# Macaron layer: gated feed-forward stages around causal rotary attention

A Trainium2 kernel in raw Bass, and a series of changes to it. Each change is traced through the code, then its result is given.

A feed-forward stage writes its output and a transposed normalized copy `xnt`, which `attention_stage` reads for 4 batches of 8 head pairs. Each pair is one `body` of 16 steps, one per head and query tile, and in it the tensor engine interleaves scores, transposes and context of the current pair with the q, k and v projections of the next. Operands are split into a high and a low part by the scalar, pool and vector engines, and `passes` lists three of the four combinations to multiply. The sync queue reloads raw weights and moves rotated halves between partitions with `shift`. Counting semaphores, some raised beforehand by a credit, are what orders the engines.

## The inputs

The reference program's inputs, by name, type and shape:

~~~text
L0_attn_x: float32 [4, 1024, 256]
L0_attn_Wq: float32 [256, 2048]
L0_attn_Wk: float32 [256, 2048]
L0_attn_Wv: float32 [256, 2048]
L0_attn_Wo: float32 [2048, 256]
L0_ffn_gate_up_proj: float32 [4, 256, 512]
L0_ffn_down_proj: float32 [4, 256, 256]
~~~

## The kernel

This version passes the check below. Parts that the changes do not touch are left out, as marked.

~~~python
from contextlib import ExitStack
import concourse.bass as bass
import numpy as np
from concourse import mybir
ALU = mybir.AluOpType
ACT = mybir.ActivationFunctionType
AX = mybir.AxisListType
F32 = mybir.dt.float32
F32R = mybir.dt.float32r
P = 128
B, S, D = 4, 1024, 256
H, HD = 16, 128
E, I = 4, 256
EPS = 1e-5
NEG = -1e30
KT = D // P
CH = 512
NCH = S // CH
NT = S // P
PAIRS = H // 2
NPAIR = B * PAIRS
HALF = HD // 2
CTX_LO_DONE_CREDIT = 1
EXP_DONE_CREDIT = 3
INNER_DONE_CREDIT = 2
INNER_LO_CREDIT = 2
OUT_ADDED_CREDIT = 1
OUT_FILLED_CREDIT = 1
P_TURNED_CREDIT = 3
PT_LO_DONE_CREDIT = 2
STORED_CREDIT = 16
XNT_STORED_CREDIT = 32
Y_ADDED_CREDIT = 2
Y_DONE_CREDIT = 2
def passes(hi_a, lo_a, hi_b, lo_b):
    return (hi_a, hi_b), (hi_a, lo_b), (lo_a, hi_b)
def f(ap):
    return ap.bitcast(F32)
def ffn_stage(nc, tag, src, dst, gate_up, down, ident, xnt):
    post = xnt is not None
    with ExitStack() as ctx:
        def sb(name, shape, dt=F32):
            return ctx.enter_context(nc.sbuf_tensor(tag + name, shape, dt))
        def ps(name, shape):
            return ctx.enter_context(nc.psum_tensor(tag + name, shape, F32))
        def signal(name):
            return ctx.enter_context(nc.semaphore(tag + name))
# ... lines 48 to 111 left out
        def _(sp):
            sp.sem_inc(stored, STORED_CREDIT)
            if post:
                sp.sem_inc(xnt_stored, XNT_STORED_CREDIT)
            sp.dma_start(x_in[:, :, :, :], src[0].rearrange("(c p e) d -> p c e d", c=NCH, e=E)).then_inc(x_loaded, 16)
            sp.dma_start(idn[:, :], ident).then_inc(id_in, 16)
            for e in range(E):
                sp.dma_start(gu_raw[:, e], gate_up[e].rearrange("(k p) n -> p k n", p=P)).then_inc(w_in[e], 16)
                sp.dma_start(dn_raw[:, e], down[e].rearrange("(k p) n -> p k n", p=P)).then_inc(w_in[e], 16)
            def batch(k, last):
                if not last:
                    sp.wait_ge(res_copied, k + 1)
                    sp.sem_inc(sp_own, 1)
                    sp.dma_start(x_in[:, :, :, :], src[k + 1].rearrange("(c p e) d -> p c e d", c=NCH, e=E)).then_inc(x_loaded, 16)
                sp.wait_ge(y_added, E * k + E + Y_ADDED_CREDIT)
                sp.sem_inc(sp_own, 1)
                sp.dma_start(dst[k].rearrange("(c p e) d -> p c e d", c=NCH, e=E), x_out[:, :, :, :]).then_inc(stored, 16)
                if post:
                    sp.wait_ge(turned_lo, groups * k + (8 if last else 12))
                    sp.sem_inc(sp_own, 1)
                    sp.dma_start(xnt[k, 0], f(xo_hi[:, :, :])).then_inc(xnt_stored, 16)
                    sp.dma_start(xnt[k, 1], f(xo_lo[:, :, :])).then_inc(xnt_stored, 16)
            with sp.Fori(0, B - 1) as k:
                batch(k, False)
            batch(B - 1, True)
            sp.wait_ge(stored, 16 * B + STORED_CREDIT)
            if post:
                sp.wait_ge(xnt_stored, 32 * B + XNT_STORED_CREDIT)
        @block.gpsimd
        def _(pool):
            pool.sem_inc(inner_lo, INNER_LO_CREDIT)
            pool.memset(mhalf[:, :], -0.5).then_inc(half_set, 1)
            pool.wait_ge(half_set, 1)
            def root(n, slot):
                pool.wait_ge(var_done, n + 1)
                pool.tensor_tensor(rstd[:, slot], var[:, slot], mhalf[:, :], ALU.pow).then_inc(rstd_done, 1)
            def batch(k, last):
                for e in range(E):
                    pool.wait_ge(inner_hi, E * k + e + 1)
                    pool.wait_ge(y_done, E * k + e - 1 + Y_DONE_CREDIT)
                    pool.tensor_tensor(in_lo[:, e % 2].rearrange("p a b -> p (a b)"), inner[:, e % 2],
                                       f(in_hi[:, e % 2].rearrange("p a b -> p (a b)")), ALU.subtract).then_inc(inner_lo, 1)
                    if e == 0 and not last:
                        root(norms * k + 1, 0)
                if post:
                    root(norms * k + (1 if last else 2), 1)
            root(0, 0)
            with pool.Fori(0, B - 1) as k:
                batch(k, False)
            batch(B - 1, True)
        @block.scalar
        def _(act):
            for e in range(E):
                act.wait_ge(w_in[e], 32)
                act.activation(gu_hi[:, e], gu_raw[:, e], ACT.Copy).then_inc(w_hi, 1)
                act.activation(dn_hi[:, e], dn_raw[:, e], ACT.Copy).then_inc(w_hi, 1)
            def turn_hi(g0, out):
                for g in range(4):
                    act.wait_ge(turned, g0 + g + 1)
                    act.activation(out(g), ps_t[:, g % 2], ACT.Copy).then_inc(turned_hi, 1)
            def batch(k, last):
                def sigmoid(e):
                    act.wait_ge(gu_done, E * k + e + 1)
                    act.wait_ge(inner_done, E * k + e - 1 + INNER_DONE_CREDIT)
                    act.activation(sig[:, e % 2], ps_g[:, e % 2], ACT.Sigmoid).then_inc(sigmoid_done, 1)
                def half(e):
                    act.wait_ge(y_done, E * k + e - 1 + Y_DONE_CREDIT)
                    act.wait_ge(inner_done, E * k + e + 1 + INNER_DONE_CREDIT)
                    act.activation(in_hi[:, e % 2].rearrange("p a b -> p (a b)"), inner[:, e % 2],
                                   ACT.Copy).then_inc(inner_hi, 1)
                sigmoid(0)
                for e in range(1, E):
                    sigmoid(e)
                    half(e - 1)
                half(E - 1)
                if not last:
                    turn_hi(groups * k + 4, lambda g: xt_part(xt_hi, g))
                if post:
                    act.wait_ge(xnt_stored, 32 * k + XNT_STORED_CREDIT)
                    turn_hi(groups * k + (4 if last else 8), lambda g: xo_part(xo_hi, g))
            turn_hi(0, lambda g: xt_part(xt_hi, g))
            with act.Fori(0, B - 1) as k:
                batch(k, False)
            batch(B - 1, True)
        @block.vector
        def _(dve):
# ... lines 198 to 240 left out
            def batch(k, last):
                silu(k, 0)
                if not last:
                    dve.wait_ge(x_loaded, 16 * k + 32)
                    norm_stats(x_in, norms * k + 1, 0)
                silu(k, 1)
                add_y(k, 0)
                if not last:
                    norm_apply(x_in, xn, norms * k + 1, 0)
                silu(k, 2)
                add_y(k, 1)
                silu(k, 3)
                add_y(k, 2)
                if not last:
                    turn_lo(groups * k + 4, lambda g: xt_part(xt_hi, g), lambda g: xt_part(xt_lo, g))
                add_y(k, 3)
                if not last:
                    dve.wait_ge(y_added, E * k + E + Y_ADDED_CREDIT)
                    keep_residual(k + 1)
                if post:
                    n = norms * k + (1 if last else 2)
                    dve.wait_ge(y_added, E * k + E + Y_ADDED_CREDIT)
                    norm_stats(x_out, n, 1)
                    norm_apply(x_out, xn_out, n, 1)
                    dve.wait_ge(xnt_stored, 32 * k + XNT_STORED_CREDIT)
                    turn_lo(groups * k + (4 if last else 8), lambda g: xo_part(xo_hi, g), lambda g: xo_part(xo_lo, g))
# ... lines 267 to 278 left out
        def _(pe):
            pe.sem_inc(y_done, Y_DONE_CREDIT)
            def turn_in(n, g0):
                pe.wait_ge(xn_done, 8 * n + 8)
                for g in range(4):
                    if not (isinstance(g0, int) and g0 + g < 2):
                        pe.wait_ge(turned_lo, g0 + g - 1)
                    for j in range(4):
# ... lines 287 to 321 left out
            def batch(k, last):
                pe.wait_ge(turned_lo, groups * k + 4)
                gate_up_of(k, 0)
                gate_up_of(k, 1)
                down_of(k, 0)
                gate_up_of(k, 2)
                down_of(k, 1)
                gate_up_of(k, 3)
                down_of(k, 2)
                if not last:
                    turn_in(norms * k + 1, groups * k + 4)
                down_of(k, 3)
                if post:
                    turn_out(norms * k + (1 if last else 2), groups * k + (4 if last else 8))
            pe.wait_ge(id_in, 16)
            turn_in(0, 0)
            pe.wait_ge(w_lo, 2 * E)
            with pe.Fori(0, B - 1) as k:
                batch(k, False)
            batch(B - 1, True)
STEPS = 2 * NT
def chunks(s):
    h, i = divmod(s, NT)
    first = 12 * h + (i if i < 4 else 4 + 2 * (i - 4))
    return [(first + c, c, min(CH, P * (i + 1) - CH * c)) for c in range(i // 4 + 1)]
NCHUNK = sum(len(chunks(s)) for s in range(STEPS))
QK_ORDER = [("q", 0), ("q", 1), ("k", 0), ("k", 1), ("q", 2), ("q", 3), ("k", 2), ("k", 3)]
QKV_ORDER = QK_ORDER + [("v", 0), ("v", 1), ("v", 2), ("v", 3)]
QKV_FILLS = dict(zip((2, 3, 4, 5, 6, 7, 10, 11, 12, 13, 14, 15), QKV_ORDER))
OUT_FILLS = {0: 0, 1: 1, 4: 2, 5: 3, 8: 4, 9: 5, 12: 6, 13: 7}
FILLS = []
for _s in range(STEPS):
    if _s in QKV_FILLS:
        FILLS.append(QKV_FILLS[_s])
    if _s in OUT_FILLS:
        FILLS.append(("o", OUT_FILLS[_s]))
WEIGHTS = [(1, "v"), (6, "o"), (8, "q"), (12, "k")]
W_INDEX = {w: n for n, (_, w) in enumerate(WEIGHTS)}
W_FIRST = ["q", "k", "v", "q", "k"]
W_BEFORE = len(W_FIRST)
QK_SPLITS = [(0, 0, 1, 0, 0), (1, 0, 1, 1, 0), (3, 0, 1, 0, 1), (6, 0, 1, 1, 1),
             (8, 1, 0, 0, 0), (9, 1, 0, 1, 0), (13, 1, 0, 0, 1), (14, 1, 0, 1, 1)]
QK_BEFORE = 4
RDEN_BEFORE = 1
def bank(kind, idx, m):
    if isinstance(m, int) and m == 0:
        return idx % 2
    return FILLS.index((kind, idx)) % 2
def attention_stage(nc, src, dst, xnt, wq, wk, wv, wo, rope, mask, ident):
    with ExitStack() as ctx:
        def sb(name, shape, dt=F32):
            return ctx.enter_context(nc.sbuf_tensor(name, shape, dt))
        def ps(name, shape):
            return ctx.enter_context(nc.psum_tensor(name, shape, F32))
        def signal(name):
            return ctx.enter_context(nc.semaphore(name))
        raw = {w: sb(f"raw_{w}", [P, KT, 2 * HD]) for w in "qkvo"}
        w_hi = {w: sb(f"w_hi_{w}", [P, KT, 2 * HD], F32R) for w in "qkvo"}
        w_lo = {w: sb(f"w_lo_{w}", [P, KT, 2 * HD], F32R) for w in "qkvo"}
        xt_hi = sb("xt_hi", [P, KT, S], F32R)
# ... lines 382 to 409 left out
        const_in = signal("const_in")
        raw_in = {w: signal(f"raw_in_{w}") for w in "qkvo"}
        q_scaled = signal("q_scaled")
        w_hi_done = signal("w_hi_done")
        w_lo_done = signal("w_lo_done")
        xt_in = [signal(f"xt_in{half}") for half in range(2)]
        x_in = [signal(f"x_in{c}") for c in range(2)]
# ... lines 417 to 425 left out
        qk_hi_done = signal("qk_hi_done")
        qk_lo_done = signal("qk_lo_done")
        v_raw_done = signal("v_raw_done")
        v_hi_done = signal("v_hi_done")
        v_lo_done = signal("v_lo_done")
        scored = signal("scored")
        part_done = signal("part_done")
# ... lines 433 to 435 left out
        pt_hi_done = signal("pt_hi_done")
        pt_lo_done = signal("pt_lo_done")
        pv_done = signal("pv_done")
        ctx_hi_done = signal("ctx_hi_done")
        ctx_lo_done = signal("ctx_lo_done")
        den_summed = signal("den_summed")
        rden_done = signal("rden_done")
# ... lines 443 to 451 left out
        def weight_view(t, w):
            return t[:, :, :].rearrange("p k (two f) -> p k two f", two=2) if w in "qk" else t[:, :, :]
        def raw_view(w):
            return raw[w][:, :, :].rearrange("p k (f two) -> p k two f", two=2) if w in "qk" else raw[w][:, :, :]
        block = ctx.enter_context(nc.Block())
        @block.sync
        def _(sp):
            w_dram = {"q": wq, "k": wk, "v": wv}
            def load_raw(w, pair):
                if w == "o":
                    view = wo[bass.ds(pair * 2 * HD, 2 * HD), :].rearrange("(h p) d -> p h d", p=P)
                else:
                    view = w_dram[w][:, bass.ds(pair * 2 * HD, 2 * HD)].rearrange("(k p) n -> p k n", p=P)
                sp.dma_start(raw[w][:, :, :], view).then_inc(raw_in[w], 16)
            def load_xt(batch):
                for half in range(2):
                    toks = slice(CH * half, CH * half + CH)
                    sp.dma_start(f(xt_hi[:, :, toks]), xnt[batch, 0][:, :, toks]).then_inc(xt_in[half], 16)
                    sp.dma_start(f(xt_lo[:, :, toks]), xnt[batch, 1][:, :, toks]).then_inc(xt_in[half], 16)
            def shift(m, g):
                sp.wait_ge(rot_done, 8 * m + 2 * g + 2)
                sp.sem_inc(sp_own, 1)
                kind, cols = g % 2, slice(CH * (g // 2), CH * (g // 2) + CH)
                sp.dma_start(qk_raw[HALF:P, kind, 1, cols], qk_raw[HALF:P, kind, 0, cols]).then_inc(parted, 16)
                sp.dma_start(qk_raw[0:HALF, kind, 1, cols], rot2[HALF:P, g % 2]).then_inc(shifted[g], 16)
                sp.wait_ge(parted, 16 * (4 * m + g + 1))
                sp.sem_inc(sp_own, 1)
                sp.dma_start(qk_raw[HALF:P, kind, 0, cols], rot2[0:HALF, g % 2]).then_inc(shifted[g], 16)
            def rows(t, b, c):
                return t[b].rearrange("(t p) d -> p t d", p=P)[:, 4 * c:4 * c + 4]
            def turn_over_x(n, b, c, store):
                sp.wait_ge(out_added, 8 * n + 2 * c + 2 + OUT_ADDED_CREDIT)
                sp.sem_inc(sp_own, 1)
                if store:
                    sp.dma_start(rows(dst, b - 1, c), x[:, 4 * c:4 * c + 4]).then_inc(x_out[c], 16)
                    sp.wait_ge(x_out[c], 16 * b)
                    sp.sem_inc(sp_own, 1)
                sp.dma_start(x[:, 4 * c:4 * c + 4], rows(src, b, c)).then_inc(x_in[c], 16)
            def body(n, b, p, kind, store=True):
                def next_raw(w, at):
                    sp.wait_ge(w_lo_done, W_BEFORE + 4 * n + W_INDEX[w] + 1)
                    sp.sem_inc(sp_own, 1)
                    load_raw(w, (p + at) % PAIRS)
                if kind == "last":
                    sp.wait_ge(v_filled, 4 * n + 4)
                    sp.sem_inc(sp_own, 1)
                    load_xt((b + 1) % B)
                next_raw("v", 2)
                if kind == "first":
                    turn_over_x(n, b, 0, store)
                shift(n + 1, 0)
                if kind == "first":
                    turn_over_x(n, b, 1, store)
                shift(n + 1, 1)
                next_raw("o", 1)
                shift(n + 1, 2)
                next_raw("q", 3)
                shift(n + 1, 3)
                next_raw("k", 3)
            def batch(b, store):
                body(b * PAIRS, b, 0, "first", store)
                with sp.Fori(1, PAIRS - 1) as p:
                    body(b * PAIRS + p, b, p, "middle")
                body(b * PAIRS + PAIRS - 1, b, PAIRS - 1, "last")
            load_xt(0)
            for w in "qkv":
                load_raw(w, 0)
            sp.dma_start(cs[:, :, :, :], rope).then_inc(const_in, 16)
            sp.dma_start(msk[:, :], mask).then_inc(const_in, 16)
            sp.dma_start(idn[:, :], ident).then_inc(const_in, 16)
            load_raw("o", 0)
            for n, w in enumerate(W_FIRST[:3]):
                sp.wait_ge(w_lo_done, n + 1)
                load_raw(w, 1)
            for g in range(4):
                shift(0, g)
            for n, w in enumerate(W_FIRST[3:]):
                sp.wait_ge(w_lo_done, 3 + n + 1)
                load_raw(w, 2)
            batch(0, False)
            with sp.Fori(1, B) as b:
                batch(b, True)
            for c in range(2):
                sp.wait_ge(out_added, 8 * NPAIR + 2 * c + 2 + OUT_ADDED_CREDIT)
                sp.dma_start(rows(dst, B - 1, c), x[:, 4 * c:4 * c + 4]).then_inc(x_out[c], 16)
            for c in range(2):
                sp.wait_ge(x_out[c], 16 * B)
            for w in "qkvo":
                sp.wait_ge(raw_in[w], 16 * (NPAIR + {"q": 3, "k": 3, "v": 2, "o": 1}[w]))
        @block.gpsimd
        def _(pool):
            def weight_lo(w, count, used, n_used):
                pool.wait_ge(w_hi_done, count)
                if used is not None:
                    pool.wait_ge(used, n_used)
                pool.tensor_tensor(weight_view(w_lo[w], w), raw_view(w), weight_view(f(w_hi[w][:, :, :]), w),
                                   ALU.subtract).then_inc(w_lo_done, 1)
            def rotate(m, idx):
                g = idx // 2
                kind, t = "qk".index(QK_ORDER[idx][0]), QK_ORDER[idx][1]
                cols = slice(256 * t, 256 * t + 256)
                pool.wait_ge(prod_done, 8 * m + idx + 1)
                if idx % 2 == 0 and not isinstance(m, int):
                    pool.wait_ge(qk_lo_done, QK_BEFORE + 8 * (m - 1) + g + 1)
                if idx % 2 == 0:
                    before = 32 * (m + 1) if g >= 2 else 32 * m
                    if not (isinstance(before, int) and before == 0):
                        pool.wait_ge(shifted[(g + 2) % 4], before)
                pool.tensor_tensor(qk_raw[:, kind, 0, cols], prod_a[:, idx % 2, 0], prod_a[:, idx % 2, 1], ALU.subtract)
                pool.tensor_tensor(rot2[:, g % 2, 256 * (t % 2):256 * (t % 2) + 256], prod_b[:, idx % 2, 0],
                                   prod_b[:, idx % 2, 1], ALU.add).then_inc(rot_done, 1)
            def qk_low(count, h, kind, half):
                toks = slice(CH * half, CH * half + CH)
                pool.wait_ge(qk_hi_done, count)
                pool.tensor_tensor(qk_lo[:, kind, h, toks], qk_raw[:, kind, h, toks], f(qk_hi[:, kind, h, toks]),
                                   ALU.subtract).then_inc(qk_lo_done, 1)
            def v_low(m, h):
                pool.wait_ge(v_hi_done, 2 * m + h + 1)
                cols = slice(HD * h, HD * h + HD)
                pool.tensor_tensor(v_lo[:, :, cols], v_raw[:, :, cols], f(v_hi[:, :, cols]),
                                   ALU.subtract).then_inc(v_lo_done, 1)
            def body(n, b, kind_of_body):
                for s in range(STEPS):
                    for j, (step, _, h, kind, half) in enumerate(QK_SPLITS):
                        if step == s:
                            qk_low(QK_BEFORE + 8 * n + j + 1, h, kind, half)
                    if s in QKV_FILLS and QKV_FILLS[s][0] != "v":
                        rotate(n + 1, QK_ORDER.index(QKV_FILLS[s]))
                    if s == 2:
                        v_low(n, 0)
                    if s == 5:
                        v_low(n, 1)
                    for idx, (step, w) in enumerate(WEIGHTS):
                        if step == s:
                            used, count = {"v": (v_filled, 4 * n + 4), "o": (out_filled, 8 * n + 4 + OUT_FILLED_CREDIT),
                                           "q": (qk_filled, 8 * n + 14), "k": (qk_filled, 8 * n + 16)}[w]
                            weight_lo(w, W_BEFORE + 4 * n + idx + 1, used, count)
            pool.memset(f(pt_hi[1][:, :, :]), 0.0).then_inc(zeroed, 1)
            pool.memset(f(v_lo[:, :, HD:]), 0.0).then_inc(zeroed, 1)
            for n, w in enumerate(W_FIRST):
                if n == 3:
                    for idx in range(8):
                        rotate(0, idx)
                    for j in range(4):
                        qk_low(j + 1, 0, j % 2, j // 2)
                weight_lo(w, n + 1, qk_filled if n >= 3 else None, 8)
            batches(pool, body)
        @block.scalar
        def _(act):
# ... lines 601 to 604 left out
            def qk_high(m, h, kind, half, n_scored):
# ... lines 606 to 608 left out
                act.wait_ge(shifted[g], 32 * (m + 1))
                if n_scored is not None:
                    act.wait_ge(scored, n_scored)
                act.activation(qk_hi[:, kind, h, toks], qk_raw[:, kind, h, toks], ACT.Copy).then_inc(qk_hi_done, 1)
# ... lines 613 to 617 left out
            def exps(n, s, slot_used=True):
                act.wait_ge(max_done, STEPS * n + s + 1)
                if slot_used:
                    before = chunks(s - 2)[-1][0] if s >= 2 else chunks(s - 2 + STEPS)[-1][0] - NCHUNK
                    act.wait_ge(p_turned, NCHUNK * n + before + 1 + P_TURNED_CREDIT)
                h, i = divmod(s, NT)
                for ci, c, k in chunks(s):
                    act.activation(probs[:, s % 2, CH * c:CH * c + k], ps_s[:, ci % 3, 0:k], ACT.Exp,
                                   bias=neg_max[:, s % 4:s % 4 + 1],
                                   accum_out=den[:, h, i, c:c + 1]).then_inc(exp_done, 1)
            def pt_high(n, s, ci, c, k):
                i = s % NT
                act.wait_ge(p_turned, NCHUNK * n + ci + 1 + P_TURNED_CREDIT)
                act.activation(pt_hi[i // 4][:, 4 * c:4 * c + k // P, P * (i % 4):P * (i % 4) + P],
                               ps_t[:, ci % 2, 0:k].rearrange("p (j q) -> p j q", q=P), ACT.Copy).then_inc(pt_hi_done, 1)
# ... lines 633 to 636 left out
            def body(n, b, kind_of_body):
                for s in range(STEPS):
                    if s in QKV_FILLS and QKV_FILLS[s][0] == "v":
                        if QKV_FILLS[s][1] == 0:
                            act.wait_ge(v_lo_done, 2 * n + 2)
                        v_copy(n + 1, QKV_FILLS[s][1])
                    m, nxt = (n, s + 1) if s + 1 < STEPS else (n + 1, 0)
                    if len(chunks(nxt)) == 1:
                        exps(m, nxt)
                    for ci, c, k in chunks(s):
                        pt_high(n, s, ci, c, k)
                    if len(chunks(nxt)) > 1:
                        exps(m, nxt)
                    if s % 4 == 3:
                        ctx_high(n, s // 4)
                    for step, w in WEIGHTS:
                        if step == s:
                            if w == "q":
                                act.wait_ge(q_scaled, n + 3)
                            else:
                                act.wait_ge(raw_in[w], 16 * n + {"v": 32, "o": 16, "k": 48}[w])
                            used, count = {"v": (v_filled, 4 * n + 4), "o": (out_filled, 8 * n + 4 + OUT_FILLED_CREDIT),
                                           "q": (qk_filled, 8 * n + 14), "k": (qk_filled, 8 * n + 16)}[w]
                            act.wait_ge(used, count)
                            act.activation(weight_view(w_hi[w], w), raw_view(w), ACT.Copy).then_inc(w_hi_done, 1)
                    for step, ahead, h, kind, half in QK_SPLITS:
                        if step == s:
                            qk_high(n + ahead, h, kind, half, NCHUNK * n + (NCHUNK // 2 if ahead else 1))
                    if s == 2:
                        v_high(n, 0, p_turned, NCHUNK * n + 1 + P_TURNED_CREDIT)
                    if s == 5:
                        v_high(n, 1, pv_done, 4 * n + 1)
            act.sem_inc(exp_done, EXP_DONE_CREDIT)
            for n, w in enumerate(W_FIRST):
                if n == 3:
                    for idx in range(4):
# ... lines 673 to 678 left out
                else:
                    act.wait_ge(raw_in[w], 16 + 16 * (n // 3))
                act.activation(weight_view(w_hi[w], w), raw_view(w), ACT.Copy).then_inc(w_hi_done, 1)
            exps(0, 0, False)
            batches(act, body)
            ctx_high(NPAIR, 0)
        @block.vector
        def _(dve):
            def scale_q(m):
                dve.wait_ge(raw_in["q"], 16 * (m + 1))
                dve.tensor_scalar(raw["q"][:, :, :], raw["q"][:, :, :], float(1.0 / np.sqrt(HD)), None,
                                  ALU.mult).then_inc(q_scaled, 1)
            def products(m, idx):
                kind, t = QK_ORDER[idx]
                pair = ps_f[:, bank(kind, t, m)].rearrange("p (a n) -> p a n", a=2)
                dve.wait_ge(qk_filled, 8 * m + idx + 1)
                before = 8 * m + idx - 1
                if not (isinstance(before, int) and before <= 0):
                    dve.wait_ge(rot_done, before)
                dve.tensor_tensor(prod_a[:, idx % 2], pair, cs[:, t], ALU.mult)
# ... lines 699 to 703 left out
            def part_maxima(n, s, which):
                i = s % NT
                ci, c, k = chunks(s)[which]
                at = which
                dve.wait_ge(scored, NCHUNK * n + ci + 1)
                if c == i // 4:
                    dve.sem_inc(dve_own, 1)
# ... lines 711 to 719 left out
                if c == i // 4:
                    dve.wait_ge(part_done, (parts[STEPS] * n if not isinstance(n, int) else 0) + parts[s] + at)
                    dve.tensor_reduce(neg_max[:, s % 4:s % 4 + 1], part_max[:, s % 2, 0:at], AX.X, ALU.max,
                                      negate=True).then_inc(max_done, 1)
            def pt_low(n, s, ci, c, k):
                i = s % NT
                at = (slice(4 * c, 4 * c + k // P), slice(P * (i % 4), P * (i % 4) + P))
                dve.wait_ge(pt_hi_done, NCHUNK * n + ci + 1)
                dve.tensor_tensor(pt_lo[i // 4][:, at[0], at[1]], ps_t[:, ci % 2, 0:k].rearrange("p (j q) -> p j q", q=P),
                                  f(pt_hi[i // 4][:, at[0], at[1]]), ALU.subtract).then_inc(pt_lo_done, 1)
            def ctx_low(n, k):
                dve.wait_ge(ctx_hi_done, 4 * n + k + 1)
                dve.tensor_tensor(ctx_lo[:, :], ps_c[:, :], f(ctx_hi[:, :]), ALU.subtract).then_inc(ctx_lo_done, 1)
            def reciprocal(n, r):
                h, c = divmod(r, 2)
                blocks = slice(4 * c, 4 * c + 4)
                dve.wait_ge(exp_done, NCHUNK * n + chunks(NT * h + 4 * c + 3)[-1][0] + 1 + EXP_DONE_CREDIT)
                if c:
                    dve.tensor_tensor(den_sum[:, h, blocks], den[:, h, blocks, 0], den[:, h, blocks, 1],
                                      ALU.add).then_inc(den_summed, 1)
                    dve.wait_ge(den_summed, 2 * n + h + 1)
                    dve.reciprocal(rden[:, h, blocks], den_sum[:, h, blocks]).then_inc(rden_done, 1)
                else:
                    dve.reciprocal(rden[:, h, blocks], den[:, h, blocks, 0]).then_inc(rden_done, 1)
            def add_out(n, w, kind):
                h = 1 if w < 4 else 0
                dve.wait_ge(out_filled, 8 * n + w + 1 + OUT_FILLED_CREDIT)
                for u in range(2):
                    t = 4 * (w // 2 % 2) + 2 * (w % 2) + u
                    last = dve.scalar_tensor_tensor(out=x[:, t], in0=ps_f[:, bank("o", w, n), D * u:D * u + D],
                                                    scalar=rden[:, h, t:t + 1], in1=x[:, t], op0=ALU.mult, op1=ALU.add)
                last.then_inc(out_added, 1)
            def body(n, b, kind_of_body):
                for s in range(STEPS):
                    m, nxt = (n, s + 1) if s + 1 < STEPS else (n + 1, 0)
                    if s == 7:
                        scale_q(n + 2)
                    part_maxima(m, nxt, 0)
                    if s in QKV_FILLS and QKV_FILLS[s][0] != "v":
                        products(n + 1, QK_ORDER.index(QKV_FILLS[s]))
                    work = chunks(s)
                    pt_low(n, s, *work[0])
                    if len(chunks(nxt)) > 1:
                        part_maxima(m, nxt, 1)
                    if len(work) > 1:
                        pt_low(n, s, *work[1])
                    if s in OUT_FILLS:
                        w = OUT_FILLS[s]
                        if w % 2 == 0:
                            dve.wait_ge(rden_done, 4 * n + w // 2 - 1 + RDEN_BEFORE)
                        if kind_of_body == "first" and w in (4, 6):
                            dve.wait_ge(x_in[w // 2 - 2], 16 * b + 16)
                        add_out(n, w, kind_of_body)
                    if s in (4, 8, 12, 15):
                        reciprocal(n, {4: 0, 8: 1, 12: 2, 15: 3}[s])
                    if s % 4 == 3:
                        ctx_low(n, s // 4)
            for t in (pt_lo[1][:, :, :], v_hi[:, :, HD:], ctx_hi[:, :], ctx_lo[:, :], w_hi["o"][:, :, :], w_lo["o"][:, :, :]):
                dve.memset(f(t), 0.0).then_inc(zeroed, 1)
            dve.memset(x[:, :, :], 0.0).then_inc(zeroed, 1)
            dve.memset(rden[:, :, :], 0.0).then_inc(rden_done, RDEN_BEFORE)
            dve.sem_inc(pt_lo_done, PT_LO_DONE_CREDIT)
            dve.sem_inc(ctx_lo_done, CTX_LO_DONE_CREDIT)
            dve.sem_inc(out_added, OUT_ADDED_CREDIT)
            scale_q(0)
            dve.wait_ge(const_in, 48)
            for idx in range(8):
                products(0, idx)
            scale_q(1)
            part_maxima(0, 0, 0)
            batches(dve, body)
            add_out(NPAIR, 0, None)
            add_out(NPAIR, 1, None)
            ctx_low(NPAIR, 0)
            add_out(NPAIR, 2, None)
            add_out(NPAIR, 3, None)
        @block.tensor
        def _(pe):
            def bank_free(n, kind, idx):
                at = FILLS.index((kind, idx)) - 2
                before, j = FILLS[at]
                back = 1 if at < 0 else 0
                if before == "o":
                    pe.wait_ge(out_added, 8 * (n - back) + j + 1 + OUT_ADDED_CREDIT)
                elif before == "v":
                    pe.wait_ge(v_raw_done, 4 * (n + 1 - back) + j + 1)
                else:
                    pe.wait_ge(prod_done, 8 * (n + 1 - back) + QK_ORDER.index((before, j)) + 1)
            def fill(m, kind, idx):
                out = ps_f[:, bank(kind, idx, m)]
                if kind == "v":
                    for u in range(2):
                        t = 2 * idx + u
                        n = 0
                        for kt in range(KT):
                            cols = slice(P * t, P * t + P)
                            for a, w in passes(xt_hi[:, kt, cols], xt_lo[:, kt, cols], w_hi["v"][:, kt], w_lo["v"][:, kt]):
                                last = pe.matmul(out[:, 256 * u:256 * u + 256], a, w, start=n == 0, stop=n == 5)
                                n += 1
                    last.then_inc(v_filled, 1)
                    return
                for two in range(2):
                    n = 0
                    for kt in range(KT):
                        cols, toks = slice(P * two, P * two + P), slice(256 * idx, 256 * idx + 256)
                        for w, a in passes(w_hi[kind][:, kt, cols], w_lo[kind][:, kt, cols], xt_hi[:, kt, toks], xt_lo[:, kt, toks]):
                            last = pe.matmul(out[:, 256 * two:256 * two + 256], w, a, start=n == 0, stop=n == 5)
                            n += 1
                last.then_inc(qk_filled, 1)
            def fill_out(w):
                h = 1 if w < 4 else 0
                for u in range(2):
                    cols = slice(P * (2 * (w % 2) + u), P * (2 * (w % 2) + u) + P)
                    n = 0
                    for a, ww in passes(ctx_hi[:, cols], ctx_lo[:, cols], w_hi["o"][:, h], w_lo["o"][:, h]):
                        last = pe.matmul(ps_f[:, bank("o", w, None), D * u:D * u + D], a, ww, start=n == 0, stop=n == 2)
                        n += 1
                last.then_inc(out_filled, 1)
            def scores(n, s, which):
                h, i = divmod(s, NT)
                ci, c, k = chunks(s)[which]
                pe.wait_ge(exp_done, NCHUNK * n + ci - 2 + EXP_DONE_CREDIT)
                j = 0
                for q, kk in passes(qk_hi[:, 0, h, P * i:P * i + P], qk_lo[:, 0, h, P * i:P * i + P],
                                    qk_hi[:, 1, h, CH * c:CH * c + k], qk_lo[:, 1, h, CH * c:CH * c + k]):
                    last = pe.matmul(ps_s[:, ci % 3, 0:k], q, kk, start=j == 0, stop=j == 2)
                    j += 1
                last.then_inc(scored, 1)
            def turn(n, s, which):
                ci, c, k = chunks(s)[which]
                pe.wait_ge(exp_done, NCHUNK * n + ci + 1 + EXP_DONE_CREDIT)
                pe.wait_ge(pt_lo_done, NCHUNK * n + ci - 1 + PT_LO_DONE_CREDIT)
                for j in range(k // P):
                    last = pe.transpose(ps_t[:, ci % 2, P * j:P * j + P], probs[:, s % 2, CH * c + P * j:CH * c + P * j + P], idn[:, :])
                last.then_inc(p_turned, 1)
            def context(h, c, blocks):
                final = 4 * c + 3
                for j in blocks:
                    first = max(0, P * (j - 4 * c))
                    v = (v_hi[:, j, HD * h:HD * h + HD], v_lo[:, j, HD * h:HD * h + HD])
                    p_ = (pt_hi[c][:, j, first:], pt_lo[c][:, j, first:])
                    for m, (a, b) in enumerate(passes(*v, *p_)):
                        last = pe.matmul(ps_c[:, first:], a, b, start=j == 0 and m == 0, stop=j == final and m == 2)
                if final in blocks:
                    last.then_inc(pv_done, 1)
            def body(n, b, kind_of_body):
                for s in range(STEPS):
                    h, i = divmod(s, NT)
                    m, nxt = (n, s + 1) if s + 1 < STEPS else (n + 1, 0)
                    if s == 3:
                        pe.wait_ge(qk_lo_done, QK_BEFORE + 8 * n)
                    if s in (7, 11):
                        pe.wait_ge(qk_lo_done, QK_BEFORE + 8 * n + (2 if s == 7 else 4))
                    if s == STEPS - 1:
                        pe.wait_ge(qk_lo_done, QK_BEFORE + 8 * n + 6)
                    scores(m, nxt, 0)
                    if s in QKV_FILLS:
                        kind, idx = QKV_FILLS[s]
                        if kind == "q" and idx in (0, 2) and kind_of_body == "last":
                            pe.wait_ge(xt_in[idx // 2], 32 * b + 64)
                        if idx == 0:
                            pe.wait_ge(w_lo_done, {"q": 4 * n + 4, "k": 4 * n + 5, "v": W_BEFORE + 4 * n + 1}[kind])
                        bank_free(n, kind, idx)
                        fill(n + 1, kind, idx)
                    if i == 0:
                        pe.wait_ge(ctx_lo_done, 4 * n + 2 * h + CTX_LO_DONE_CREDIT)
                        pe.wait_ge(pt_lo_done, NCHUNK * n + 12 * h + PT_LO_DONE_CREDIT)
                    if i == 4:
                        pe.wait_ge(ctx_lo_done, 4 * n + 2 * h + 1 + CTX_LO_DONE_CREDIT)
                        pe.wait_ge(pt_lo_done, NCHUNK * n + 12 * h + 4 + PT_LO_DONE_CREDIT)
                        pe.wait_ge(v_lo_done, 2 * n + h + 1)
                    if i < 4:
                        context(1 - h, 1, (2 * i, 2 * i + 1))
                    else:
                        context(h, 0, (i - 4,))
                    turn(n, s, 0)
                    if len(chunks(nxt)) > 1:
                        scores(m, nxt, 1)
                    if s in OUT_FILLS:
                        w = OUT_FILLS[s]
                        if w % 2 == 0:
                            pe.wait_ge(ctx_lo_done, 4 * n + w // 2 + CTX_LO_DONE_CREDIT)
                        if w == 4:
                            pe.wait_ge(w_lo_done, W_BEFORE + 4 * n + W_INDEX["o"] + 1)
                        bank_free(n, "o", w)
                        fill_out(w)
                    if len(chunks(s)) > 1:
                        turn(n, s, 1)
            pe.sem_inc(out_filled, OUT_FILLED_CREDIT)
            pe.sem_inc(p_turned, P_TURNED_CREDIT)
            for half in range(2):
                pe.wait_ge(xt_in[half], 32)
            order = QKV_ORDER
            for at, (kind, idx) in enumerate(order):
                if idx == 0:
                    pe.wait_ge(w_lo_done, "qkv".index(kind) + 1)
                if at >= 2:
                    before, j = order[at - 2]
                    if before == "v":
                        pe.wait_ge(v_raw_done, j + 1)
                    else:
                        pe.wait_ge(prod_done, QK_ORDER.index((before, j)) + 1)
                fill(0, kind, idx)
            pe.wait_ge(const_in, 48)
            pe.wait_ge(qk_lo_done, 2)
            scores(0, 0, 0)
            pe.wait_ge(v_raw_done, 4)
            pe.wait_ge(zeroed, 9)
            batches(pe, body)
            n = NPAIR
            for w in range(2):
                pe.wait_ge(ctx_lo_done, 4 * n + CTX_LO_DONE_CREDIT)
                bank_free(n, "o", w)
                fill_out(w)
            pe.wait_ge(pt_lo_done, NCHUNK * n + PT_LO_DONE_CREDIT)
            context(1, 1, range(8))
            for w in range(2, 4):
                pe.wait_ge(ctx_lo_done, 4 * n + 1 + CTX_LO_DONE_CREDIT)
                pe.wait_ge(out_added, 8 * n + w + OUT_ADDED_CREDIT)
                fill_out(w)
# ... lines 940 to 949 left out
_INS = ['L0_attn_x', 'L0_attn_Wq', 'L0_attn_Wk', 'L0_attn_Wv', 'L0_attn_Wo', 'L0_ffn_gate_up_proj', 'L0_ffn_down_proj']
def macaron(nc, x, wq, wk, wv, wo, gate_up, down, rope, mask, ident, out):
    x1 = nc.dram_tensor("x1", [B, S, D], F32).ap()
    x2 = nc.dram_tensor("x2", [B, S, D], F32).ap()
    xnt = nc.dram_tensor("xnt", [B, 2, P, KT * S], F32).ap().rearrange("b h p (k t) -> b h p k t", k=KT)
# ... lines 955 to 957 left out
def kernel(**inputs):
# ... lines 959 to 964 left out
    for name, value in [(name, inputs[name]) for name in _INS] + list(constants().items()):
        a = _np.ascontiguousarray(value)
        arrays[f"in_{name}_dram"] = a
        args.append(nc.dram_tensor(f"in_{name}_dram", a.shape, _mybir.dt.from_np(a.dtype), kind="ExternalInput").ap())
    args.append(nc.dram_tensor("out_0_dram", (B, S, D), F32, kind="ExternalOutput").ap())
# ... lines 970 to 973 left out
~~~

## The check

Each version is built for the chip and then run in the instruction-level simulator with its race detector on. The run must end, and the outputs must be finite and agree with the reference within bounds. A version can fail by a data race (a PSUM bank conflict among them), a semaphore race, a deadlock, NaN or inf, wrong values, a read of memory that it has not written, or a refusal by the build. The simulator fills memory that was never written with NaN and refuses most reads of bytes that still belong to an earlier tile.

## Change 1, to the kernel above

~~~diff
--- before.py
+++ after.py
@@ -496,18 +496,18 @@
                     sp.wait_ge(v_filled, 4 * n + 4)
                     sp.sem_inc(sp_own, 1)
                     load_xt((b + 1) % B)
-                next_raw("v", 2)
+                next_raw("q", 2)
                 if kind == "first":
                     turn_over_x(n, b, 0, store)
+                next_raw("k", 2)
                 shift(n + 1, 0)
                 if kind == "first":
                     turn_over_x(n, b, 1, store)
                 shift(n + 1, 1)
                 next_raw("o", 1)
+                next_raw("v", 2)
                 shift(n + 1, 2)
-                next_raw("q", 3)
                 shift(n + 1, 3)
-                next_raw("k", 3)
             def batch(b, store):
                 body(b * PAIRS, b, 0, "first", store)
                 with sp.Fori(1, PAIRS - 1) as p:
@@ -520,7 +520,7 @@
             sp.dma_start(msk[:, :], mask).then_inc(const_in, 16)
             sp.dma_start(idn[:, :], ident).then_inc(const_in, 16)
             load_raw("o", 0)
-            for n, w in enumerate(W_FIRST[:3]):
+            for n, w in enumerate("qkv"):
                 sp.wait_ge(w_lo_done, n + 1)
                 load_raw(w, 1)
             for g in range(4):
~~~

The sync queue's body now reloads `raw["q"]` and `raw["k"]` before `shift(n + 1, 0)` and at pair offset 2 instead of 3, and reloads `raw["v"]` after `raw["o"]`. Two things are to be checked: whether the `w_lo_done` counts that `next_raw` waits for can be reached before the shifts queued behind it, and whether each reload brings the pair that the next weight split expects.

`W_INDEX` is v 0, o 1, q 2, k 3. In body `n = 0` the first wait on the sync queue is therefore `next_raw("q", 2)`, for `w_lo_done` at 5 + 0 + 2 + 1 = 8. The pool's prologue adds 5, and its body adds one for v at step 1, for o at step 6 and for q at step 8.

In step 6 the pool issues `rotate` with m = 1, idx = 4 ahead of `weight_lo` for o. There g is 2, so it waits for `shifted[0]` at 32 * 2 = 64. `shift(0, 0)` gave 32. The other 32 come from `shift(1, 0)`, which stands behind `next_raw("q", 2)`. Sync holds with 6 of 8, the pool holds with 32 of 64, and each needs the other.

The prologue leaves pair 2 in `raw["q"]` and `raw["k"]` for body 0's split, so the reload in body 0 must bring pair 3 for body 1. Offset 2 fetches pair 2 again, a second fault, but body 1 is never reached.

Verdict: it deadlocks.

Result: the version deadlocked.

~~~text
DeadlockException: Deadlock detected!
simulate(): machine quiescent with 7 timeline(s) still parked — deadlock:
  Core 0: PL waits for SP, SP waits for PL.
  The program has branches, so an instruction said to be still to come may never run.
  Core 0: PL is stuck at I-1827 (TensorTensor, kernel.py:560): shifted0 (Sem150) is 32 and must be >= 64. SP I-1153 (DMACopy, kernel.py:476) would add 16, but comes 8 instructions after I-1142, where SP is stuck; 11 more instructions would add to it.
  Core 0: SP is stuck at I-1142 (EventSemaphore, just before kernel.py:465): w_lo_done (Sem136) is 6 and must be >= 8. PL I-1769 (TensorTensor, kernel.py:547) adds 1 on each pass of its loop, and PL is stuck in that loop at I-1827; 11 more instructions would add to it.
[cut]
~~~

## Change 2, to the kernel above

~~~diff
--- before.py
+++ after.py
@@ -772,7 +772,7 @@
                         add_out(n, w, kind_of_body)
                     if s in (4, 8, 12, 15):
                         reciprocal(n, {4: 0, 8: 1, 12: 2, 15: 3}[s])
-                    if s % 4 == 3:
+                    if s % 8 == 7:
                         ctx_low(n, s // 4)
             for t in (pt_lo[1][:, :, :], v_hi[:, :, HD:], ctx_hi[:, :], ctx_lo[:, :], w_hi["o"][:, :, :], w_lo["o"][:, :, :]):
                 dve.memset(f(t), 0.0).then_inc(zeroed, 1)
~~~

The vector engine now calls `ctx_low` at steps 7 and 15 of a body instead of at steps 3, 7, 11 and 15. Two things are to be checked: whether `ctx_lo_done` still reaches every count that the tensor engine waits for, and whether `ctx_lo` holds the low part of the same context quarter as `ctx_hi` at each `fill_out`.

`ctx_lo_done` starts at its credit of 1. In body 0 the tensor engine waits at step 0 for 1, and at step 4, where `i == 4`, for 0 + 0 + 1 + 1 = 2. Beyond the credit only `ctx_low` raises it, and the vector engine's first call now stands at step 7.

Before step 7 the vector engine must pass `pt_low` of step 4, whose first chunk is ci = 4, so it waits for `pt_hi_done` at 5. The scalar engine's `pt_high` for that chunk waits for `p_turned` at 4 + 1 + 3 = 8. The credit of 3 and the turns of chunks 0 to 3 make 7. The eighth comes from `turn(n, s, 0)` in step 4, which the tensor engine issues after its wait for `ctx_lo_done`. Tensor waits for vector, vector for scalar, scalar for tensor.

`ctx_high` is still called with quarters 0 to 3, while `ctx_low` takes only 1 and 3. `fill_out(2)` would pair quarter 0's `ctx_hi` with an older `ctx_lo`. That second fault lies behind the step 4 wait and is never met.

Verdict: it deadlocks.

Result: the version deadlocked.

~~~text
DeadlockException: Deadlock detected!
simulate(): machine quiescent with 9 timeline(s) still parked — deadlock:
  Core 0: ACT waits for PE, PE waits for DVE, DVE waits for ACT.
  The program has branches, so an instruction said to be still to come may never run.
  Core 0: ACT is stuck at I-2308 (Activation, kernel.py:631): p_turned (Sem163) is 7 and must be >= 8. PE I-4705 (Matmult, kernel.py:853) adds 1 on each pass of its loop, and PE is stuck in that loop at I-4847; 71 more instructions would add to it.
  Core 0: PE is stuck at I-4847 (EventSemaphore, just before kernel.py:862): ctx_lo_done (Sem168) is 1 and must be >= 2. DVE I-3515 (TensorTensor, kernel.py:732) would add 1, but comes 62 instructions after I-3411, where DVE is stuck; 6 more instructions would add to it.
[cut]
~~~

## Change 3, to the kernel above

This one passes the check and is taken as given; a later change starts from it.

~~~diff
--- before.py
+++ after.py
@@ -862,6 +862,18 @@
                         last = pe.matmul(ps_c[:, first:], a, b, start=j == 0 and m == 0, stop=j == final and m == 2)
                 if final in blocks:
                     last.then_inc(pv_done, 1)
+            def add_context(n, h, i):
+                if i == 0:
+                    pe.wait_ge(ctx_lo_done, 4 * n + 2 * h + CTX_LO_DONE_CREDIT)
+                    pe.wait_ge(pt_lo_done, NCHUNK * n + 12 * h + PT_LO_DONE_CREDIT)
+                if i == 4:
+                    pe.wait_ge(ctx_lo_done, 4 * n + 2 * h + 1 + CTX_LO_DONE_CREDIT)
+                    pe.wait_ge(pt_lo_done, NCHUNK * n + 12 * h + 4 + PT_LO_DONE_CREDIT)
+                    pe.wait_ge(v_lo_done, 2 * n + h + 1)
+                if i < 4:
+                    context(1 - h, 1, (2 * i, 2 * i + 1))
+                else:
+                    context(h, 0, (i - 4,))
             def body(n, b, kind_of_body):
                 for s in range(STEPS):
                     h, i = divmod(s, NT)
~~~

## Change 4, to the kernel above

~~~diff
--- before.py
+++ after.py
@@ -520,14 +520,11 @@
             sp.dma_start(msk[:, :], mask).then_inc(const_in, 16)
             sp.dma_start(idn[:, :], ident).then_inc(const_in, 16)
             load_raw("o", 0)
-            for n, w in enumerate(W_FIRST[:3]):
+            for n, w in enumerate(W_FIRST):
                 sp.wait_ge(w_lo_done, n + 1)
-                load_raw(w, 1)
+                load_raw(w, 1 + n // 3)
             for g in range(4):
                 shift(0, g)
-            for n, w in enumerate(W_FIRST[3:]):
-                sp.wait_ge(w_lo_done, 3 + n + 1)
-                load_raw(w, 2)
             batch(0, False)
             with sp.Fori(1, B) as b:
                 batch(b, True)
~~~

The sync queue's prologue now makes all five reloads of `W_FIRST` in one loop ahead of the four `shift(0, g)` calls, where the last two came after them. Two things are to be checked: whether `load_raw(w, 1 + n // 3)` fetches the same pairs as before, and whether `w_lo_done` can reach 4 and 5 before any `shift(0, g)` has been issued.

`W_FIRST` is q, k, v, q, k, and `1 + n // 3` gives 1, 1, 1, 2, 2. Those are the pairs that the two loops fetched, each behind the same `w_lo_done` count of n + 1. The data of the reloads is right.

For n = 3 the sync queue waits for `w_lo_done` at 4, with every `shift(0, g)` still behind it. The pool's prologue adds 3 for q, k and v. At `n == 3` it runs `rotate(0, idx)` for all eight indices before it reaches the fourth `weight_lo`. Indices 0 to 3 have g of 0 or 1 and `before = 0`, so they need no shift, and `rot_done` rises to 4. Index 4 has g = 2 and `before = 32`, and waits on `shifted[(2 + 2) % 4]`, which is `shifted[0]`.

Only `shift(0, 0)` adds to that semaphore in the prologue. From the pool it needs no more than `rot_done` at 2, but sync has not issued it. Sync waits for the fourth `weight_lo`, the pool waits for `shift(0, 0)`, and the counts stay at 3 and 0.

Verdict: it deadlocks.

Result: the version deadlocked.

~~~text
DeadlockException: Deadlock detected!
simulate(): machine quiescent with 50 timeline(s) still parked — deadlock:
  core 0 I-1110: parked on SemWait { wait: SyncWait { sync_type: semaphore, id: 136, ant_name: Some("w_lo_done"), wait_mode: sem_ge_imm, wait_value: Some(4), wait_reg: None }, receive_overhead_ns: 0 }
  core 0 I-1738: parked on SemWait { wait: SyncWait { sync_type: semaphore, id: 150, ant_name: Some("shifted0"), wait_mode: sem_ge_imm, wait_value: Some(32), wait_reg: None }, receive_overhead_ns: 35 }
  core 0 I-1739: parked on DeviceAcquire { device: Engine { engine: Pool, component: WAIT_STAGE }, role: OTHER, parts: DeviceParts { mask: 65535, mode: 0 } }
  core 0 I-1741: parked on DeviceAcquire { device: Engine { engine: Pool, component: WAIT_STAGE }, role: OTHER, parts: DeviceParts { mask: 65535, mode: 0 } }
[cut]
~~~

## Change 5, to the kernel above

~~~diff
--- before.py
+++ after.py
@@ -525,9 +525,6 @@
                 load_raw(w, 1)
             for g in range(4):
                 shift(0, g)
-            for n, w in enumerate(W_FIRST[3:]):
-                sp.wait_ge(w_lo_done, 3 + n + 1)
-                load_raw(w, 2)
             batch(0, False)
             with sp.Fori(1, B) as b:
                 batch(b, True)
@@ -537,7 +534,7 @@
             for c in range(2):
                 sp.wait_ge(x_out[c], 16 * B)
             for w in "qkvo":
-                sp.wait_ge(raw_in[w], 16 * (NPAIR + {"q": 3, "k": 3, "v": 2, "o": 1}[w]))
+                sp.wait_ge(raw_in[w], 16 * (NPAIR + (1 if w == "o" else 2)))
         @block.gpsimd
         def _(pool):
             def weight_lo(w, count, used, n_used):
@@ -547,12 +544,10 @@
                 pool.tensor_tensor(weight_view(w_lo[w], w), raw_view(w), weight_view(f(w_hi[w][:, :, :]), w),
                                    ALU.subtract).then_inc(w_lo_done, 1)
             def rotate(m, idx):
+                kind, t = divmod(idx, 4)
                 g = idx // 2
-                kind, t = "qk".index(QK_ORDER[idx][0]), QK_ORDER[idx][1]
                 cols = slice(256 * t, 256 * t + 256)
                 pool.wait_ge(prod_done, 8 * m + idx + 1)
-                if idx % 2 == 0 and not isinstance(m, int):
-                    pool.wait_ge(qk_lo_done, QK_BEFORE + 8 * (m - 1) + g + 1)
                 if idx % 2 == 0:
                     before = 32 * (m + 1) if g >= 2 else 32 * m
                     if not (isinstance(before, int) and before == 0):
~~~

The prologue's pair-2 loads of `raw["q"]` and `raw["k"]` are dropped with matching final counts, and `rotate` takes `kind, t` from `divmod(idx, 4)` and loses its `qk_lo_done` wait. Two things are to be checked: whether `raw_in["q"]` and `raw_in["k"]` reach the counts their readers wait for, and whether `rotate` writes the block of `qk_raw` that `products` computed and `shift` moves.

The prologue now loads `raw["q"]` twice, which leaves `raw_in["q"]` at 32. In body 0 `scale_q(2)` at step 7 waits for 48. The third load is `next_raw("q", 3)`, behind `w_lo_done` at 8, which counts the split that `scale_q(2)` feeds. The `k` split waits for 48 likewise. The new final counts equal the loads issued, but these readers would block in body 0.

An earlier fault lies in the prologue. `products` and `shift` follow `QK_ORDER`: indices 0, 1 are q and 2, 3 are k, both in columns 0 to 511. `divmod(idx, 4)` makes indices 0 to 3 all kind 0, columns 0 to 1023. `shift(0, 1)` waits only for `rot_done` at 4, which those four satisfy, and then reads `qk_raw[HALF:P, kind, 0, cols]` with kind 1, columns 0 to 511.

Kind 1 is first written at index 4, and no wait puts `shift(0, 1)` after it. The copy reads bytes that `attention_stage` has not written, before body 0 starts. The dropped `qk_lo_done` wait applies only to later pairs.

Verdict: it reads memory that it has not written, or goes out of bounds.

Result: the version read memory that it had not written, or went out of bounds.

~~~text
RuntimeError: Attempt to read data for sbuf tensor qk_raw (id: 53) accessed memory that's potentially conflicting with
  - ffn1_x_in (line 43, 
~~~

## Change 6, on top of change 3

~~~diff
--- before.py
+++ after.py
@@ -347,15 +347,15 @@
 NCHUNK = sum(len(chunks(s)) for s in range(STEPS))
 QK_ORDER = [("q", 0), ("q", 1), ("k", 0), ("k", 1), ("q", 2), ("q", 3), ("k", 2), ("k", 3)]
 QKV_ORDER = QK_ORDER + [("v", 0), ("v", 1), ("v", 2), ("v", 3)]
-QKV_FILLS = dict(zip((2, 3, 4, 5, 6, 7, 10, 11, 12, 13, 14, 15), QKV_ORDER))
-OUT_FILLS = {0: 0, 1: 1, 4: 2, 5: 3, 8: 4, 9: 5, 12: 6, 13: 7}
+QKV_FILLS = dict(zip((0, 2, 3, 4, 6, 7, 8, 10, 11, 12, 14, 15), QKV_ORDER))
+OUT_FILLS = {1: 0, 2: 1, 5: 2, 6: 3, 9: 4, 10: 5, 13: 6, 14: 7}
 FILLS = []
 for _s in range(STEPS):
     if _s in QKV_FILLS:
         FILLS.append(QKV_FILLS[_s])
     if _s in OUT_FILLS:
         FILLS.append(("o", OUT_FILLS[_s]))
-WEIGHTS = [(1, "v"), (6, "o"), (8, "q"), (12, "k")]
+WEIGHTS = [(1, "v"), (7, "o"), (9, "q"), (12, "k")]
 W_INDEX = {w: n for n, (_, w) in enumerate(WEIGHTS)}
 W_FIRST = ["q", "k", "v", "q", "k"]
 W_BEFORE = len(W_FIRST)
@@ -893,17 +893,8 @@
                             pe.wait_ge(w_lo_done, {"q": 4 * n + 4, "k": 4 * n + 5, "v": W_BEFORE + 4 * n + 1}[kind])
                         bank_free(n, kind, idx)
                         fill(n + 1, kind, idx)
-                    if i == 0:
-                        pe.wait_ge(ctx_lo_done, 4 * n + 2 * h + CTX_LO_DONE_CREDIT)
-                        pe.wait_ge(pt_lo_done, NCHUNK * n + 12 * h + PT_LO_DONE_CREDIT)
-                    if i == 4:
-                        pe.wait_ge(ctx_lo_done, 4 * n + 2 * h + 1 + CTX_LO_DONE_CREDIT)
-                        pe.wait_ge(pt_lo_done, NCHUNK * n + 12 * h + 4 + PT_LO_DONE_CREDIT)
-                        pe.wait_ge(v_lo_done, 2 * n + h + 1)
-                    if i < 4:
-                        context(1 - h, 1, (2 * i, 2 * i + 1))
-                    else:
-                        context(h, 0, (i - 4,))
+                    if i % 4:
+                        add_context(n, h, i)
                     turn(n, s, 0)
                     if len(chunks(nxt)) > 1:
                         scores(m, nxt, 1)
@@ -917,6 +908,8 @@
                         fill_out(w)
                     if len(chunks(s)) > 1:
                         turn(n, s, 1)
+                    if i % 4 == 0:
+                        add_context(n, h, i)
             pe.sem_inc(out_filled, OUT_FILLED_CREDIT)
             pe.sem_inc(p_turned, P_TURNED_CREDIT)
             for half in range(2):
~~~

The steps of `QKV_FILLS`, `OUT_FILLS` and two `WEIGHTS` entries move, and `body` calls `add_context`, at the end of the step when `i % 4 == 0`. Two things are to be checked: whether `bank` and `bank_free` keep each `ps_f` bank until its reader is done under the new `FILLS` order, and whether `pt_hi`, `pt_lo` and `v_hi` stay intact until the later `context` calls read them.

`FILLS` still has 20 entries with banks alternating by index, and `body` issues `fill` before `fill_out` in a step, as the list is built. `bank_free` waits for the reader of entry index - 2. Entry 0, q0, waits for o7 one body back, `out_added` at 8n + 1. At n = 0 that is the credit, and the prologue's v2 is covered by `pe.wait_ge(v_raw_done, 4)`. Entry 1, o0, waits for v3, `v_raw_done` at 4n + 4. After the loop o0 and o1 share bank 1, and o1 waits for `out_added` at 8n + 2, o0's own add.

The late `context` follows its step's `turn`. At i = 0 that turn releases `pt_high` into `pt_hi[0]` while the call reads `pt_hi[1]`; at i = 4 the two swap. The next rewrite of a buffer needs a turn issued behind its last `context`, and matmuls complete in program order (the Trainium skill, "TensorE: Matmul & The Clock Gate"). `pt_lo` follows `pt_hi_done`. `v_high(n, 0, ...)` needs step 0's turn, but the late call there reads head 1, whose replacement is passed `pv_done` at 4n + 1. The moved o and q splits keep their waits, which can be met: o3 in step 6 brings `out_filled` to 8n + 5 for the split in step 7, and q3 in step 7 brings `qk_filled` to 8n + 14 for the one in step 9.

Verdict: it passes the check.

Result: the version passed the check.

## Change 7, on top of change 6

~~~diff
--- before.py
+++ after.py
@@ -360,7 +360,7 @@
 W_FIRST = ["q", "k", "v", "q", "k"]
 W_BEFORE = len(W_FIRST)
 QK_SPLITS = [(0, 0, 1, 0, 0), (1, 0, 1, 1, 0), (3, 0, 1, 0, 1), (6, 0, 1, 1, 1),
-             (8, 1, 0, 0, 0), (9, 1, 0, 1, 0), (13, 1, 0, 0, 1), (14, 1, 0, 1, 1)]
+             (8, 1, 0, 0, 0), (10, 1, 0, 1, 0), (13, 1, 0, 0, 1), (14, 1, 0, 1, 1)]
 QK_BEFORE = 4
 RDEN_BEFORE = 1
 def bank(kind, idx, m):
@@ -908,8 +908,6 @@
                         fill_out(w)
                     if len(chunks(s)) > 1:
                         turn(n, s, 1)
-                    if i % 4 == 0:
-                        add_context(n, h, i)
             pe.sem_inc(out_filled, OUT_FILLED_CREDIT)
             pe.sem_inc(p_turned, P_TURNED_CREDIT)
             for half in range(2):
~~~

The head-0 `k` entry of `QK_SPLITS` moves from step 9 to step 10, and the `add_context` call for `i % 4 == 0` at the end of each step is removed. Two things are to be checked: whether `qk_lo_done` still covers that split before the scores that read it, and whether every key block, with its `start` flag and its waits, still goes into `ps_c`.

The moved entry of `QK_SPLITS` keeps position j = 5, and the scalar and pool loops read the same list. Its `qk_low` raises `qk_lo_done` to `QK_BEFORE` + 8n + 6 from step 10. The tensor engine waits for exactly that count at step 15, ahead of `scores` for the next pair's step 0. The split is covered.

`context` sets `start=j == 0 and m == 0`, and inside `body` block 0 is passed only for i = 0 and i = 4. The remaining call stands under `if i % 4:`, so neither is issued. In body 0 the first call is `context(1, 1, (2, 3))` at step 1, with `start` false over all 512 columns of `ps_c`. No earlier matmul of this stage writes `ps_c`, and none of the nine `zeroed` memsets covers it.

A matmul without the flag adds where an older matmul left the written bit set (the Trainium skill, "PSUM — Partial Sum Buffer"). It reads what the feed-forward stage left there, which the check refuses and a chip would sum where that bit is set. The lost blocks and the lost `ctx_lo_done` and `v_lo_done` waits are further faults, met after this read.

Verdict: it reads memory that it has not written, or goes out of bounds.

Result: the version read memory that it had not written, or went out of bounds.

~~~text
RuntimeError: Attempt to read data for psum tensor ps_c (id: 7) accessed memory that's potentially conflicting with
  - ffn1_ps_u (line 45, 
~~~
